# A change to a kernel

A Trainium2 kernel in raw Bass. Each change is traced through the code before it is run; then its result is given, and at the end why.

## The inputs

The reference program's inputs, by name, type and shape:

~~~text
x: float32 [3125, 256]
src: int32 [100000]
dst: int32 [100000]
edge_weight: float32 [100000]
L0_gnn_wq: float32 [256, 256]
L0_gnn_bq: float32 [256]
L0_gnn_wk: float32 [256, 256]
L0_gnn_bk: float32 [256]
L0_gnn_wv: float32 [256, 256]
L0_gnn_bv: float32 [256]
L0_gnn_ws: float32 [256, 256]
L0_gnn_bs: float32 [256]
L0_gnn_we: float32 [1, 1]
L0_gnn_be: float32 [1]
L0_gnn_g1: float32 [256]
L0_gnn_b1: float32 [256]
L0_gnn_g2: float32 [256]
L0_gnn_b2: float32 [256]
L0_gnn_w_ff1: float32 [256, 512]
L0_gnn_b_ff1: float32 [512]
L0_gnn_w_ff2: float32 [512, 256]
L0_gnn_b_ff2: float32 [256]
L0_ffn_router_w: float32 [32, 256]
L0_ffn_router_b: float32 [32]
L0_ffn_W1: float32 [32, 256, 64]
L0_ffn_b1: float32 [32, 64]
L0_ffn_W2: float32 [32, 64, 256]
L0_ffn_b2: float32 [32, 256]
~~~

## The kernel

This version passes the check below. Parts that the changes do not touch are left out, as marked.

~~~python
import concourse.bass as bass
from concourse import mybir
from contextlib import ExitStack
F32 = mybir.dt.float32
F32R = mybir.dt.float32r
BF16 = mybir.dt.bfloat16
I32 = mybir.dt.int32
U32 = mybir.dt.uint32
ALU = mybir.AluOpType
ACT = mybir.ActivationFunctionType
AX = mybir.AxisListType.X
N, D, E = 3125, 256, 100000
# ... lines 13 to 17 left out
P = 128
TILE = 125
NT = N // TILE
KH = D // P
CHUNK = 128
SUB = 2
PC = 8
PP = 98
EROW = PC * CHUNK
# ... lines 27 to 39 left out
SLOTS = NG * GROUP
SBLK = SLOTS // P
LO = 128
ROW = NT * LO
DIST = 5
TABW = 2 * CHUNK + 3 * CHUNK // 2
BIG = 1e30
# ... lines 47 to 51 left out
MJ = MB // 2
# ... lines 53 to 58 left out
SCH = [(c, min(512, ROW - c)) for c in range(0, ROW, 512)]
TRG = [(g, min(4, NT - g)) for g in range(0, NT, 4)]
class Order:
    def __init__(self, eng, sem, per=None):
        self.eng, self.sem, self.per, self.base, self.n = eng, sem, per, 0, 0
    def begin(self, t):
        self.base, self.n = t * self.per, 0
    def end(self):
        assert self.n == self.per, (self.n, self.per)
    def __call__(self, ins, mark=None):
        ins.then_inc(self.sem, 1)
        self.n += 1
        self.eng.wait_ge(self.sem, self.base + self.n)
        if mark is not None:
            self.eng.sem_inc(mark, 1)
def gnn_moe(nc, x, src, dst, edge_weight, wq, bq, wk, bk, wv, bv, ws, bs, we, be, g1, b1, g2, b2,
            w_ff1, b_ff1, w_ff2, b_ff2, router_w, router_b, W1, eb1, W2, eb2, out):
    ctx = ExitStack()
    with ctx:
        def sb(name, shape, dt=F32):
            return ctx.enter_context(nc.sbuf_tensor(name, shape, dt))
        def sem(name):
            return ctx.enter_context(nc.semaphore(name))
        def sem2(name):
            return [sem(name + "0"), sem(name + "1")]
        edge_tab = nc.dram_tensor("edge_tab", [NC, TABW], F32)
        term_rows = nc.dram_tensor("term_rows", [3, SLOTS * SUB, CHUNK], BF16)
        dist_dram = nc.dram_tensor("dist_dram", [DIST, LO], BF16)
# ... lines 87 to 93 stand in the diff
        step_col = sb("step_col", [P, SBLK])
        win_col = sb("win_col", [P, NW // TILE])
# ... lines 96 to 98 left out
        before = sb("before", [P, P])
        node_id = sb("node_id", [P, NT])
        wq_sb = sb("wq_sb", [P, KH, D])
        wk_sb = sb("wk_sb", [P, KH, D])
# ... lines 103 to 116 left out
        row = {k: v[0] for k, v in rows.items()}
        with nc.sbuf_tensor("kT", [P, KH, NT, LO], F32) as kT, nc.sbuf_tensor("tables", [P, KH * ROW], F32) as tables:
            pass
# ... lines 120 to 129 stand in the diff
            at[0] += cols
            assert at[0] <= ARENA, at[0]
            return arena[0:rows_, at[0] - cols:at[0]]
        step_space = at[0]
        w_e, neg_e = view(EROW, PP), view(EROW + 1, PP)
# ... lines 135 to 151 left out
        diag_c, diag_e = s_diag.rearrange("p (b e) -> p b e", b=PS), e_diag.rearrange("p (b e) -> p b e", b=4)
        c_row = view(SLOTS)
# ... lines 154 to 160 stand in the diff
        STAGES = 4
# ... lines 162 to 178 stand in the diff
            for d in shape:
                n *= d
            v = view(n)
# ... lines 182 to 184 left out
        gT, x1T, xfT = two(FF // P, TILE), two(KH, TILE), two(KH, TILE)
        x1c, xf = two(D), two(D)
# ... lines 187 to 194 stand in the diff
        ES, AHEAD, FILL = 8, 5, 6
        EVEN = TILE // 16 * 16
        w1s = V_buf[:, 0:2 * ES * KH * HID].rearrange("p (s c) -> p s c", s=2 * ES)
        w2s = V_buf[:, 2 * ES * KH * HID:2 * ES * (KH * HID + W2_ROW)].rearrange("p (s c) -> p s c", s=2 * ES)
# ... lines 199 to 204 left out
        from_row, to_row = view(MJ).bitcast(U32), view(MJ).bitcast(U32)
# ... lines 206 to 210 left out
        cidx = sb("cidx", [P, SUB, SBLK], U32)
# ... lines 212 to 219 left out
        st1 = wv_sb[0:TILE, 0, 0:6 * NT].rearrange("p (t c) -> p t c", c=6)
        small_at = [0]
        def small(cols):
            small_at[0] += cols
            return wk_sb[0:TILE, 0, small_at[0] - cols:small_at[0]]
        st2, st3 = (small(2 * 6).rearrange("p (s c) -> p s c", s=2) for _ in range(2))
        mv2, mv3 = (small(2 * 2).rearrange("p (s c) -> p s c", s=2) for _ in range(2))
        minus_half = sb("minus_half", [TILE, 1])
        rs2, rs3 = small(2), small(2)
        mean, rstd = sb("mean", [TILE, NT]), sb("rstd", [TILE, NT])
# ... lines 230 to 235 stand in the diff
        XLOADS = 5
        (pads_set, dst_in, edges_in, scal_in, kv_params_in, params_in, pool_ord, consts_set, dist_in, ws_set,
         ones_set) = (sem(n) for n in (
            "pads_set", "dst_in", "edges_in", "scal_in", "kv_params_in", "params_in", "pool_ord", "consts_set",
            "dist_in", "ws_set", "ones_set"))
        dve_mark, pool_mark = sem("dve_mark"), sem("pool_mark")
        dve_ord, diag_set, rows_bc, dist_set = sem("dve_ord"), sem("diag_set"), sem("rows_bc"), sem("dist_set")
        guard_set, val_set, tab_stored = sem("guard_set"), sem("val_set"), sem("tab_stored")
# ... lines 244 to 250 stand in the diff
        excluded, xb_set = sem("excluded"), sem("xb_set")
        h_ready, hT_ps, hT_ready, kq_ps, vs_ps, k_ready, q_ready, vs_ready = (sem(n) for n in (
            "h_ready", "hT_ps", "hT_ready", "kq_ps", "vs_ps", "k_ready", "q_ready", "vs_ready"))
        q_stored = sem2("q_stored")
        rows_in = sem2("rows_in")
        dist_done, x_ready, y_ready, prod_done, sum_ord, sums_ready = (sem(n) for n in (
            "dist_done", "x_ready", "y_ready", "prod_done", "sum_ord", "sums_ready"))
        stored = [sem(f"stored{q}") for q in range(STAGES)]
        q_in, a_in = sem2("q_in"), sem2("a_in")
        k_hi_set, k_split, q_hi_set, q_split = (sem(n) for n in ("k_hi_set", "k_split", "q_hi_set", "q_split"))
        (gidx_set, s_ready, s_used, nmax_set, e_ready, p_ready, front_ord, tr_ready, pt_ready, attn_done, o_used, back_ord,
         x1_ready) = (sem(n) for n in (
            "gidx_set", "s_ready", "s_used", "nmax_set", "e_ready", "p_ready", "front_ord", "tr_ready", "pt_ready",
            "attn_done", "o_used", "back_ord", "x1_ready"))
        (x1s_set, x1n_set, x1b_set, x2s_set, x2_set) = (sem(n) for n in ("x1s_set", "x1n_set", "x1b_set", "x2s_set", "x2_set"))
        st2_set, mv2_set, rs2_set, st3_set, mv3_set, rs3_set = (sem(n) for n in (
            "st2_set", "mv2_set", "rs2_set", "st3_set", "mv3_set", "rs3_set"))
        (x1c_set, x1T_ps, x1T_set, f1_ps, g_set, f2_ps, y2_used, xf_set, xfc_set, xfT_ps, xfT_set, lg_ps,
         lg_set) = (sem(n) for n in (
            "x1c_set", "x1T_ps", "x1T_set", "f1_ps", "g_set", "f2_ps", "y2_used", "xf_set", "xfc_set", "xfT_ps", "xfT_set",
            "lg_ps", "lg_set"))
        (w_made, hot_set, ranks_ps, own_set, placed, ids_ps, rows_set, rows_stored, ones_row, xsT_ps, xsT_set,
# ... lines 273 to 292 stand in the diff
                front(2 * i + 1, 1, i)
                back(2 * i, 0, i)
                front(2 * i + 2, 0, i + 1)
                back(2 * i + 1, 1, i)
# ... lines 297 to 309 left out
        def pipeline(eng, *stages, n=NT, per=2):
            most = max(lag for _, lag in stages)
            begin = -(-(most + per + 1) // per)
            end = n // per
            def at_time(i, r):
                for step, lag in stages:
                    c = r - lag
                    if not (isinstance(i, int) and not 0 <= per * i + c < n):
                        step(per * i + c, c % per, i + c // per)
            for t in range(per * begin):
                at_time(t // per, t % per)
            with eng.Fori(begin, end) as i:
                for r in range(per):
                    at_time(i, r)
            for t in range(per * end, n + most):
                at_time(t // per, t % per)
# ... lines 326 to 352 left out
        def wait_from(eng, s, value):
            if not (isinstance(value, int) and value <= 0):
                eng.wait_ge(s, value)
# ... lines 356 to 375 left out
        def _(sp):
            for i in range(XLOADS):
                c = slice(i * NT // XLOADS, (i + 1) * NT // XLOADS)
                for rows_ in (slice(0, EVEN), slice(EVEN, TILE)):
                    sp.dma_start(V[rows_, c, :], x_t[rows_, c, :]).then_inc(nodes_in[i], 16)
            sp.wait_ge(pads_set, 3)
            whole = E // EROW
            cut = whole // 16 * 16
            for ap, dram, s in ((di, dst, dst_in), (w_e, edge_weight, edges_in), (si, src, edges_in)):
                v = dram[0:whole * EROW].rearrange("(p j) -> p j", j=EROW)
                sp.dma_start(ap[0:cut, 0:EROW], v[0:cut, :]).then_inc(s, 16)
                sp.dma_start(ap[cut:whole, 0:EROW], v[cut:whole, :]).then_inc(s, 16)
                sp.dma_start(ap[whole:whole + 1, 0:E - whole * EROW], dram[whole * EROW:E].unsqueeze(0)).then_inc(s, 16)
# ... lines 389 to 395 left out
            sp.wait_ge(code_set, 1)
            sp.wait_ge(val_set, 1)
# ... lines 398 to 404 stand in the diff
                                 ).then_inc(terms_stored, 16)
            def load_rows(n, s):
                sp.dma_start(dist_rows[2:DIST, s, :], term_rows.ap().rearrange("c i e -> c (i e)")[
                    :, bass.ds(n * LOADW, LOADW)]).then_inc(rows_in[s], 16)
            sp.wait_ge(terms_stored, 16 * SUB * SBLK)
            load_rows(0, 0)
            load_rows(1, 1)
# ... lines 412 to 422 stand in the diff
                    load_rows(2 * i + j // LOADG + 2, j // LOADG)
                sp.wait_ge(sums_ready, g + 1)
                sp.dma_start(adj_v[:, bass.ds(g * GROUP, GROUP), :],
                             stage[0:TILE, j % STAGES, :, :]).then_inc(stored[j % STAGES], 16)
            turns(sp, put)
            for t in range(2, 4):
# ... lines 429 to 439 stand in the diff
                    sp.dma_start(x_all[rows_, c, :], x_t[rows_, c, :]).then_inc(nodes_in[i], 16)
            def put_rows(t, s, u):
                sp.wait_ge(xf_set, t + 1)
                sp.dma_start(rows_t[:, bass.ds(t, 1), 0:D].rearrange("p t d -> p (t d)"), node_tile(xf_all, t)).then_inc(rows_stored, 16)
                sp.dma_start(rows_t[:, bass.ds(t, 1), D:2 * D].rearrange("p t d -> p (t d)"), node_tile(x1, t)).then_inc(rows_stored, 16)
# ... lines 445 to 447 left out
            for j in range(MJ):
                s = j % ES
                if j >= ES:
                    sp.wait_ge(o_ps, j - ES + 1)
                expert = sp.value_load(own_i[2 * j:2 * j + 1, 0:1], min_val=0, max_val=NEXP - 1)
                sp.dma_start(w1s[:, 2 * s, :], w1_v[:, bass.ds(expert, 1), :].rearrange("p e c -> p (e c)")
                             ).then_inc(w_in[s], 16)
                sp.dma_start(w2s[0:XROW, 2 * s, :], w2_v[:, bass.ds(expert, 1), :].rearrange("r e c -> r (e c)")
                             ).then_inc(w_in[s], 16)
            for s in range(ES):
                sp.wait_ge(out_done[s], 16 * (MJ // ES))
        @block.gpsimd
        def _(pool):
            nc.gpsimd.memset(ident[:, :], 0.0).then_inc(pool_ord, 1)
            nc.gpsimd.memset(before[:, :], 1.0).then_inc(pool_ord, 1)
            nc.gpsimd.iota(node_id[:, :], [[TILE, NT]], base=1, channel_multiplier=1,
                           allow_small_or_imprecise_dtypes=True).then_inc(consts_set, 1)
            pool.wait_ge(pool_ord, 2)
            nc.gpsimd.affine_select(out=ident[:, :], in_=ident[:, :], compare_op=ALU.not_equal, fill=1.0, base=0,
                                    pattern=[[-1, P]], channel_multiplier=1).then_inc(consts_set, 1)
            nc.gpsimd.memset(ones[:, :], 1.0).then_inc(consts_set, 1)
            nc.gpsimd.iota(iota_c[:, :], [[1, PS], [PS, PP]], base=0, channel_multiplier=0,
                           allow_small_or_imprecise_dtypes=True).then_inc(consts_set, 1)
            nc.gpsimd.iota(iota_row[:, :], [[1, P]], base=0, channel_multiplier=0,
                           allow_small_or_imprecise_dtypes=True).then_inc(consts_set, 1)
            nc.gpsimd.iota(step_col[:, :], [[P, SBLK]], base=0, channel_multiplier=1,
                           allow_small_or_imprecise_dtypes=True).then_inc(consts_set, 1)
            nc.gpsimd.iota(win_col[:, :], [[TILE, NWB]], base=0, channel_multiplier=1,
# ... lines 476 to 481 stand in the diff
                d = ws_sb[:, k, k * P:(k + 1) * P]
                nc.gpsimd.tensor_tensor(d, d, ident[:, :], ALU.add).then_inc(ws_set, 1)
# ... lines 484 to 487 left out
            for b in range(SBLK):
# ... lines 489 to 495 stand in the diff
            pool.wait_ge(q_stored[0], 16 * (NT // 2 + 1))
            pool.wait_ge(q_stored[1], 16 * (NT // 2))
# ... lines 498 to 501 left out
            def fetch(t, s, u):
# ... lines 503 to 509 stand in the diff
                nc.gpsimd.indirect_dma_start(
                    A_sb[0:TILE, s, :], None, adj.ap()[0:early_rows if isinstance(t, int) and t < 2 else SLOTS * WIN, :],
                    bass.IndirectOffsetOnAxis(ap=gidx[0:TILE, s:s + 1], axis=0)).then_inc(a_in[s], 16)
            each(pool, fetch)
            def ffn_offset(t, s, u):
                pool.wait_ge(x1c_set, t + 1)
                pool.sem_inc(pool_mark, 1)
                nc.gpsimd.tensor_tensor(node_tile(x1, t), node_tile(x1, t), row["bf2"][0:TILE, :], ALU.add).then_inc(x1b_set, 1)
            def norm_offset(t, s, u):
# ... lines 519 to 521 left out
                nc.gpsimd.tensor_tensor(node_tile(x_all, t), node_tile(x_all, t), row["b2"][0:TILE, :], ALU.add).then_inc(xb_set, 1)
# ... lines 523 to 539 left out
            for j in range(-AHEAD, MJ):
                g = j + AHEAD
                if g < MJ:
# ... lines 543 to 549 stand in the diff
                                                 ys[:, j % ES, :], None, bounds_check=N - 1, oob_is_err=False
                                                 ).then_inc(out_done[j % ES], 16)
        @block.scalar
        def _(act):
# ... lines 554 to 558 left out
            act.wait_ge(consts_set, NCONST)
            nc.scalar.mul(bqs_col[:, :], bq_col[:, :], SCALE).then_inc(q_ready, 1)
            act.wait_ge(stats_set, 1)
            def n_norm(t, s, u):
                wait_from(act, hT_ps, t - 1)
                nc.scalar.activation(h[:, s, :], node_tile(V, t), ACT.Identity, bias=nmr[:, bass.ds(t, 1)],
                                     scale=rstd[:, bass.ds(t, 1)]).then_inc(h_ready, 1)
            def n_front(t, s, u):
                act.wait_ge(hT_ps, t + 1)
                wait_from(act, vs_ps, t - 1)
                nc.scalar.copy(hT[:, s, :, :], bank[2 + s][:, 0:KH * TILE].rearrange("p (k t) -> p k t", k=KH)).then_inc(hT_ready, 1)
            def n_back(t, s, u):
# ... lines 571 to 577 left out
                wait_from(act, q_stored[s], 16 * u)
                for m in range(KH):
                    ins = nc.scalar.activation(qs[:, s, m, :], bank[4 + s][:, (KH + m) * TILE:(KH + m + 1) * TILE], ACT.Identity,
                                               bias=bqs_col[:, m:m + 1], scale=SCALE)
# ... lines 582 to 591 stand in the diff
                step(2 * i + 1, 1, i, i + 1)
            act.wait_ge(stats_set, 2)
            with act.Fori(1, KV_FIRST) as i:
# ... lines 595 to 609 left out
            def query_parts(t, s, u):
                act.wait_ge(q_in[s], 16 * (u + 1))
                wait_from(act, s_ready, len(SCH) * (t - 1))
                nc.scalar.copy(q_hi[:, s, :, :], qT[:, s, :, :]).then_inc(q_hi_set, 1)
            act.wait_ge(terms_stored, 16 * SUB * SBLK)
            def columns(g, j, i):
# ... lines 616 to 618 left out
                for k in range(GC):
                    i = g * GC + k
                    ins = nc.scalar.activation(Ys[:, q, k, :], bank[2 + s][:, k * LO:(k + 1) * LO], ACT.Relu,
                                               scale=nval_tab[:, bass.ds(i, 1)])
                ins.then_inc(y_ready, 1)
            turns(act, columns)
# ... lines 625 to 632 stand in the diff
                nc.scalar.copy(k_hi[:, :, j, :], kT[:, :, j, :]).then_inc(k_hi_set, 1)
# ... lines 634 to 643 stand in the diff
                            act.wait_ge(nmax_set, t_next + 1)
                        exps(t_next, 1 - s, g - 1)
                if t_next is not None:
                    exps(t_next, 1 - s, len(SCH) - 1)
            assert len(TRG) == len(SCH)
            act.wait_ge(k_ready, NT)
            act.wait_ge(sums_ready, NG)
            for t in range(2):
# ... lines 652 to 657 stand in the diff
            for t in range(2):
                weights(t, t, t + 1, 0)
            with act.Fori(1, NT // 2 - 1) as i:
# ... lines 661 to 665 left out
            def f_pick(t, s, u):
                act.wait_ge(x1n_set, t + 1)
                wait_from(act, x1T_ps, t - 1)
                nc.scalar.copy(x1c[0:TILE, s, :], node_tile(x1, t)).then_inc(x1c_set, 1)
            def f_copy(t, s, u):
                act.wait_ge(x1T_ps, t + 1)
                wait_from(act, f1_ps, t - 1)
                nc.scalar.copy(x1T[:, s, :, :], bank[s][:, 0:KH * TILE].rearrange("p (k t) -> p k t", k=KH)).then_inc(x1T_set, 1)
# ... lines 674 to 720 left out
        def _(dve):
# ... lines 722 to 748 left out
            def st_tile(st, t):
                return st[:, bass.ds(t, 1), :].rearrange("p t c -> p (t c)")
# ... lines 751 to 758 left out
            for part in ((0,), range(1, XLOADS)):
# ... lines 760 to 763 left out
                t0, t1 = part[0] * NT // XLOADS, (part[-1] + 1) * NT // XLOADS
# ... lines 765 to 847 left out
                od(V_.tensor_copy(c_row[:, c:c + n], bank[c // 512][:, 0:n]))
            od(V_.memset(keep_tab[:, 0:1], 0.0))
# ... lines 850 to 856 stand in the diff
            dve.wait_ge(tab_set, SBLK)
            dve.wait_ge(terms_stored, 16 * SUB * SBLK)
            def query_rest(t, s, u):
                dve.wait_ge(q_hi_set, t + 1)
                V_.tensor_tensor(q_lo[:, s, :, :], qT[:, s, :, :], q_hi[:, s, :, :].bitcast(F32), ALU.subtract).then_inc(q_split, 1)
# ... lines 862 to 871 left out
            def sums(g, j, i):
# ... lines 873 to 875 left out
                for k in range(GROUP):
# ... lines 877 to 885 left out
                    else:
                        ins = V_.scalar_tensor_tensor(stage[0:TILE, q, k, :], prev,
                                                      keep_tab[0:TILE, bass.ds(g * GROUP + k, 1)], ps, ALU.mult, ALU.add)
                    ins.then_inc(sum_ord if k < GROUP - 1 else sums_ready, 1)
                    if not (isinstance(i, int) and i == TURNS - 1 and j > BODY - STAGES):
# ... lines 891 to 897 stand in the diff
                j = slice(c // LO, (c + n) // LO)
                dve.wait_ge(k_hi_set, b + 1)
                V_.tensor_tensor(k_lo[:, :, j, :], kT[:, :, j, :], k_hi[:, :, j, :].bitcast(F32), ALU.subtract).then_inc(k_split, 1)
            def exclude(t, s, u):
                dve.wait_ge(a_in[s], 16 * (u + 1))
                wait_from(dve, tr_ready, len(TRG) * (t - 1))
                V_.tensor_scalar(Z[0:TILE, s, :], A_sb[0:TILE, s, :], 0.0, -BIG, ALU.is_equal, ALU.mult).then_inc(excluded, 1)
            def guard(t, s, u):
                f_ord.begin(t)
                dve.wait_ge(excluded, t + 1)
                for b, (c, n) in enumerate(SCH):
                    dve.wait_ge(s_ready, len(SCH) * t + b + 1)
                    dve.sem_inc(dve_mark, 1)
                    V_.tensor_tensor_reduce(out=Z[0:TILE, s, c:c + n], in0=bank[b % 4][0:TILE, 0:n], in1=Z[0:TILE, s, c:c + n],
                                            scale=1.0, scalar=-BIG, op0=ALU.add, op1=ALU.max,
                                            accum_out=mx[:, b:b + 1]).then_inc(s_used, 1)
                dve.wait_ge(s_used, len(SCH) * (t + 1))
# ... lines 915 to 937 stand in the diff
                query_rest(t, t, 0)
            for b in range(len(SCH)):
                key_rest(b)
# ... lines 941 to 956 stand in the diff
                v = node_tile(x1, t)
                dve.wait_ge(x1s_set, t + 1)
                V_.scalar_tensor_tensor(v, v, rstd[:, bass.ds(t, 1)], row["b1"][0:TILE, :], ALU.mult, ALU.add).then_inc(x1n_set, 1)
            def y2_sum(t, s, u):
                dve.wait_ge(f2_ps, t + 1)
                dve.wait_ge(x1b_set, t + 1)
                V_.tensor_tensor(node_tile(x1, t), bank[4 + s][0:TILE, 0:D], node_tile(x1, t), ALU.add).then_inc(y2_used, 1)
            def y2_stats(t, s, u):
                dve.wait_ge(y2_used, t + 1)
                dve.sem_inc(dve_mark, 1)
                V_.bn_stats(st2[:, s, :], node_tile(x1, t)).then_inc(st2_set, 1)
            def y2_var(t, s, u):
                dve.wait_ge(st2_set, t + 1)
                dve.sem_inc(dve_mark, 1)
                V_.bn_aggr(mv2[:, s, :], st2[:, s, :]).then_inc(mv2_set, 1)
            def x2_scale(t, s, u):
                v = node_tile(x1, t)
                dve.wait_ge(rs2_set, 2 * t + 2)
                V_.scalar_tensor_tensor(v, v, mv2[:, s, 0:1], row["g2"][0:TILE, :], ALU.subtract, ALU.mult).then_inc(x2s_set, 1)
# ... lines 976 to 1075 left out
        def _(pe):
            mm = nc.tensor.matmul
# ... lines 1078 to 1163 left out
            def front(t, s, u):
                pe.wait_ge(q_split, t + 1)
                for b, (c, n) in enumerate(SCH):
                    ahead = len(SCH) - 4
                    wait_from(pe, s_used, len(SCH) * t + (b - 3 if b >= 4 else min(b + 1 - ahead, 0)))
                    if isinstance(t, int) and t == 0:
                        pe.wait_ge(k_split, b + 1)
                    j = slice(c // LO, (c + n) // LO)
                    parts = [(q, v, k) for k in range(KH) for q, v in ((q_hi, k_hi), (q_hi, k_lo), (q_lo, k_hi))]
                    for i, (q, v, k) in enumerate(parts):
                        ins = mm(bank[b % 4][0:TILE, 0:n], q[:, s, k, :], v[:, k, j, :].rearrange("p j l -> p (j l)"),
                                 start=(i == 0), stop=(i == len(parts) - 1))
# ... lines 1176 to 1190 stand in the diff
                    ins.then_inc(tr_ready, 1)
                    if g:
                        weigh(g - 1)
# ... lines 1194 to 1200 stand in the diff
                pe.wait_ge(x1c_set, t + 1)
                wait_from(pe, x1T_set, t - 1)
# ... lines 1203 to 1217 left out
            def r_tr(t, s, u):
# ... lines 1219 to 1221 left out
                transposed(xf[0:TILE, s, :] if picked else node_tile(xf_all, t), bank[6 + s]).then_inc(xfT_ps, 1)
# ... lines 1223 to 1237 left out
            for i in range(XLOADS):
                pe.wait_ge(placed, i + 1)
                for t in range(i * NT // XLOADS, (i + 1) * NT // XLOADS):
                    ins = mm(bank[4][:, 0:2 * MJ], in_slot[:, t, :], in_tile[:, t, :], start=(t == 0), stop=(t == NT - 1))
# ... lines 1242 to 1248 stand in the diff
                ins.then_inc(xsT_ps, 1)
            def e_1(j, s, u):
                pe.wait_ge(xsT_set, j + 1)
                pe.wait_ge(w_in[s], 64 * (u + 1))
# ... lines 1253 to 1288 left out
~~~

## The check

Each version is built for the chip and then run in the instruction-level simulator with its race detector on. The run must end, and the outputs must be finite and agree with the reference within bounds. A version can fail by a data race, a semaphore race, a deadlock, NaN or inf, wrong values, a read of memory that it has not written, or a refusal by the build. The simulator fills memory that was never written with NaN and refuses most reads of bytes that still belong to an earlier tile.

## Change 1, to the kernel above

~~~diff
--- before.py
+++ after.py
@@ -87,7 +87,8 @@
         adj = nc.dram_tensor("adj", [SLOTS * WIN, ROW], F32)
         rows_dram = nc.dram_tensor("rows_dram", [N, 2 * D], F32)
         w_dram = nc.dram_tensor("w_dram", [NEXP, XROW, W2_ROW], F32)
-        q_dram = nc.dram_tensor("q_dram", [NT, P, KH * TILE], F32)
+        q_dram = nc.dram_tensor("q_dram", [NT, P, KH * TILE + D], F32)
+        y_dram = nc.dram_tensor("y_dram", [N, D], F32)
         ident = sb("ident", [P, P])
         ones = sb("ones", [P, P])
         iota_row = sb("iota_row", [P, P])
@@ -120,10 +121,14 @@
         k_lo = sb("k_lo", [P, KH, NT, LO], F32R)
         k_hi = sb("k_hi", [P, KH, NT, LO], F32R)
         q_hi, q_lo = sb("q_hi", [P, 2, KH, TILE], F32R), sb("q_lo", [P, 2, KH, TILE], F32R)
-        V_buf = sb("V", [P, NT * D])
+        with nc.sbuf_tensor("V", [P, NT * D], F32) as V_buf, nc.sbuf_tensor("late", [P, NT * D], F32) as late:
+            pass
+        v_parts = sb("v_parts", [P, 2, NT * D], F32R)
         V = V_buf[0:TILE, :].rearrange("p (t d) -> p t d", d=D)
-        x1 = sb("x1", [TILE, NT, D])
+        x1 = kT[:, :, :, :].rearrange("p k j l -> p (k j l)")[0:TILE, :].rearrange("p (t d) -> p t d", d=D)
         ARENA = 19050
+        with (nc.sbuf_tensor("p_hi", [P, 2, 4, TILE], F32R) as p_hi, nc.sbuf_tensor("p_lo", [P, 2, 4, TILE], F32R) as p_lo):
+            pass
         arena = sb("arena", [P, ARENA])
         at = [0]
         def view(cols, rows_=P):
@@ -154,7 +159,10 @@
         code_tab, nval_tab = (tables[:, i * SLOTS * SUB:(i + 1) * SLOTS * SUB] for i in range(2))
         keep_tab = tables[:, 2 * SLOTS * SUB:2 * SLOTS * SUB + SLOTS]
         h = view(2 * D, TILE).rearrange("p (s d) -> p s d", s=2)
-        hT, qs = (view(2 * KH * TILE).rearrange("p (s k t) -> p s k t", s=2, k=KH) for _ in range(2))
+        hT = view(2 * KH * TILE).rearrange("p (s k t) -> p s k t", s=2, k=KH)
+        out_rows = view(2 * (KH * TILE + D)).rearrange("p (s c) -> p s c", s=2)
+        qs = out_rows[:, :, 0:KH * TILE].rearrange("p s (k t) -> p s k t", k=KH)
+        skip_out = out_rows[:, :, KH * TILE:KH * TILE + D]
         win_of = view(TILE, TILE)
         pick = view(WIN * TILE, TILE).rearrange("p (q m) -> p q m", q=WIN)
         at[0] = step_space
@@ -162,17 +170,19 @@
         Xs = view(STAGES * GC * TILE).rearrange("p (s k m) -> p s k m", s=STAGES, k=GC)
         Ys = view(STAGES * GC * LO).rearrange("p (s k l) -> p s k l", s=STAGES, k=GC)
         stage = view(STAGES * GROUP * LO).rearrange("p (s k l) -> p s k l", s=STAGES, k=GROUP)
+        sums_end = at[0]
         assert at[0] <= SBLK * SUB * TABW
         at[0] = SBLK * SUB * TABW
         LOADW = LOADG * GC * CHUNK
         dist_rows = view(LOADW)[0:DIST, :].bitcast(BF16).rearrange("p (s c) -> p s c", s=2)
         assert at[0] <= edges_end
         step_end = at[0]
-        at[0] = 0
-        PT = view(2 * NT * TILE).rearrange("p (s j d) -> p s j d", s=2, j=NT)
+        assert 2 * 2 * 4 * TILE <= sums_end
+        at[0] = sums_end
         Z = view(2 * ROW).rearrange("p (s c) -> p s c", s=2)
+        assert at[0] >= step_end
         A_sb = view(2 * ROW).rearrange("p (s c) -> p s c", s=2)
-        assert at[0] - 2 * ROW >= step_end
+        skip_in, y_out = (view(2 * D, TILE).rearrange("p (s c) -> p s c", s=2) for _ in range(2))
         at[0] = 0
         def two(*shape):
             n = 2
@@ -187,8 +197,7 @@
         x_all = tables[0:TILE, 0:NT * D].rearrange("p (t d) -> p t d", d=D)
         xf_all = x_all
         RT = NT * NEXP
-        k_flat = kT[:, :, :, :].rearrange("p k j l -> p (k j l)")
-        lg, work, hot32, total, upto, fresh = (k_flat[:, i * RT:(i + 1) * RT] for i in range(6))
+        lg, work, hot32, total, upto, fresh = (late[:, i * RT:(i + 1) * RT] for i in range(6))
         hot = hot32.bitcast(BF16)[:, 0:RT]
         by_tile = lambda ap: ap.rearrange("p (t e) -> p t e", e=NEXP)
         by_exp = lambda ap: ap.rearrange("p (e t) -> p e t", t=NT)
@@ -230,6 +239,7 @@
         var, dif = sb("var", [TILE, NT]), sb("dif", [TILE, NT])
         nmr = tables[0:TILE, KH * ROW - 7 * NT:KH * ROW - 6 * NT]
         mx, mxr, nmax, den, rden = (small(n) for n in (8, 1, 2, 2, 2))
+        den_parts = small(2 * len(SCH)).rearrange("p (s c) -> p s c", s=2)
         has = small(2)
         yt = ws_sb[0:TILE, 0, :]
         bank = [ctx.enter_context(nc.psum_tensor(f"bank{i}", [P, 512], F32)) for i in range(8)]
@@ -244,7 +254,7 @@
         terms_stored = sem("terms_stored")
         code_set, idx_set, rel_set, tabT_done, tab_set, keep_set = (sem(n) for n in (
             "code_set", "idx_set", "rel_set", "tabT_done", "tab_set", "keep_set"))
-        gath_in = [sem(f"gath_in{b}") for b in range(SBLK)]
+        slot_in = [sem(f"slot_in{b}") for b in range(SBLK)]
         last_set, spread_ps, arow_set = (sem(n) for n in ("last_set", "spread_ps", "arow_set"))
         stats_set = sem("stats_set")
         nodes_in = [sem(f"nodes_in{i}") for i in range(XLOADS)]
@@ -273,20 +283,28 @@
          hid_ps, hid_set, o_ps, ys_set) = (sem(n) for n in (
             "w_made", "hot_set", "ranks_ps", "own_set", "placed", "ids_ps", "rows_set", "rows_stored", "ones_row",
             "xsT_ps", "xsT_set", "hid_ps", "hid_set", "o_ps", "ys_set"))
-        xs_in, w_in, out_done = ([sem(f"{n}{q}") for q in range(ES)] for n in ("xs_in", "w_in", "out_done"))
+        w_in, out_done = ([sem(f"{n}{q}") for q in range(ES)] for n in ("w_in", "out_done"))
+        skip_got, y_stored = sem2("skip_got"), sem2("y_stored")
+        y_got = [sem(f"y_got{i}") for i in range(3)]
+        p_split = sem("p_split")
+        EDGE_ROWS = 16 * SUB
         NWB = NW // TILE
-        NCONST = 9
+        NCONST = 10
         x_t = x.rearrange("(t p) d -> p t d", p=TILE)
         rows_t = rows_dram.ap().rearrange("(t p) c -> p t c", p=TILE)
         w1_v = W1.rearrange("e (p k) h -> p e (k h)", k=KH)
         w2_v = w_dram.ap().rearrange("e r c -> r e c")
         adj_v = adj.ap().rearrange("(s d) (h l) -> (d h) s l", d=WIN, l=LO)
         q_v = q_dram.ap().rearrange("t p c -> p t c")
+        y_v = y_dram.ap().rearrange("(t p) d -> p t d", p=TILE)
         edge_tab_v = edge_tab.ap().rearrange("(p k) c -> p k c", k=PC)
         def node_tile(v, t):
             return v[:, bass.ds(t, 1), :].rearrange("p t d -> p (t d)")
         R_LAG = 7
         KV_FIRST = 7
+        Y_PARTS = ((0, 5), (5, 14), (14, NT - 3))
+        V_PARTS = [slice(i * NT // 5 * D, (i + 1) * NT // 5 * D) for i in range(5)]
+        assert SBLK == ES
         SPREAD_AT, ROWS_AT, COUNTS_AT = 4, 10, 11
         def skewed(eng, front, back, pause=None):
             def pair(i):
@@ -398,7 +416,7 @@
             for rows_ in (slice(0, cut), slice(cut, PP)):
                 sp.dma_start(edge_tab_v[rows_, :, :], tab_e[rows_, :, :]).then_inc(tab_stored, 16)
             for b in range(SBLK):
-                sp.wait_ge(gath_in[b], 16 * SUB)
+                sp.wait_ge(slot_in[b], 16 * SUB)
                 for u in range(SUB):
                     sp.dma_start(term_rows.ap().rearrange("c (i u) e -> i c u e", u=SUB)[b * P:(b + 1) * P, :, u, :],
                                  gath[:, b, u, 2 * CHUNK:TABW].bitcast(BF16).rearrange("p (c e) -> p c e", c=3)
@@ -412,11 +430,19 @@
             def load_q(t, s, u):
                 wait_from(sp, q_split, t - 1)
                 sp.dma_start(qT[:, s, :, :].rearrange("p k t -> p (k t)"),
-                             q_v[:, bass.ds(t, 1), :].rearrange("p t c -> p (t c)")).then_inc(q_in[s], 16)
+                             q_v[:, bass.ds(t, 1), 0:KH * TILE].rearrange("p t c -> p (t c)")).then_inc(q_in[s], 16)
+            def load_skip(t):
+                if t >= 2:
+                    sp.wait_ge(o_used, t - 1)
+                sp.dma_start(skip_in[:, t % 2, :], q_v[0:TILE, t, KH * TILE:KH * TILE + D]).then_inc(skip_got[t % 2], 16)
+            def store_y(t):
+                sp.wait_ge(x1_ready, t + 1)
+                sp.dma_start(y_v[:, t, :], y_out[:, t % 2, :]).then_inc(y_stored[t % 2], 16)
             sp.wait_ge(q_stored[0], 16 * (NT // 2 + 1))
             sp.wait_ge(q_stored[1], 16 * (NT // 2))
             for t in range(2):
                 load_q(t, t, 0)
+                load_skip(t)
             def put(g, j, i):
                 if j % LOADG == LOADG - 2 and not (isinstance(i, int) and i == TURNS - 1):
                     sp.wait_ge(dist_done, g + 2)
@@ -429,11 +455,19 @@
                 load_q(t, t % 2, t // 2)
                 for dst_ap, src_ap in w_parts[2 * (t - 2):2 * (t - 1)]:
                     sp.dma_start(dst_ap, src_ap, allow_slow_non_contiguous=True).then_inc(w_made, 16)
-            with sp.Fori(2, NT // 2) as i:
-                load_q(2 * i, 0, i)
-                load_q(2 * i + 1, 1, i)
-            load_q(NT - 1, 0, NT // 2)
+            load_q(4, 0, 2)
+            for t in range(NT - 3):
+                load_skip(t + 2)
+                store_y(t)
+                if t + 5 < NT:
+                    load_q(t + 5, (t + 5) % 2, (t + 5) // 2)
+            load_skip(NT - 1)
             sp.wait_ge(s_ready, len(SCH) * NT)
+            for i, (t0, t1) in enumerate(Y_PARTS):
+                for s in range(2):
+                    sp.wait_ge(y_stored[s], 16 * ((t1 + 1 - s) // 2))
+                for rows_ in (slice(0, EVEN), slice(EVEN, TILE)):
+                    sp.dma_start(x1[rows_, t0:t1, :], y_v[rows_, t0:t1, :]).then_inc(y_got[i], 16)
             for i in range(XLOADS):
                 c = slice(i * NT // XLOADS, (i + 1) * NT // XLOADS)
                 for rows_ in (slice(0, EVEN), slice(EVEN, TILE)):
@@ -476,6 +510,8 @@
                            allow_small_or_imprecise_dtypes=True).then_inc(consts_set, 1)
             nc.gpsimd.memset(kT[:, :, :, TILE:LO], 0.0).then_inc(consts_set, 1)
             nc.gpsimd.memset(minus_half[:, :], -0.5).then_inc(consts_set, 1)
+            pool.wait_ge(consts_set, NCONST - 1)
+            nc.gpsimd.memset(skip_out[TILE // 32 * 32:P, :, :], 0.0).then_inc(consts_set, 1)
             pool.wait_ge(kv_params_in, 16 * len(first_params))
             pool.wait_ge(consts_set, NCONST)
             for k in range(KH):
@@ -489,7 +525,7 @@
                 for u in range(SUB):
                     nc.gpsimd.indirect_dma_start(
                         gath[:, b, u, :], None, edge_tab.ap()[:, :],
-                        bass.IndirectOffsetOnAxis(ap=cidx[:, u, b:b + 1], axis=0)).then_inc(gath_in[b], 16)
+                        bass.IndirectOffsetOnAxis(ap=cidx[:, u, b:b + 1], axis=0)).then_inc(slot_in[b], 16)
             nc.gpsimd.memset(dist_rows[0:2, :, :], 1.0).then_inc(ones_set, 1)
             pool.wait_ge(arow_set, 1)
             pool.wait_ge(keep_set, 1)
@@ -503,7 +539,7 @@
                 if isinstance(t, int) and t == 2:
                     for q in range(STAGES):
                         pool.wait_ge(stored[q], 16 * (NG // STAGES))
-                wait_from(pool, p_ready, t - 1)
+                wait_from(pool, p_ready, len(SCH) * (t - 1))
                 nc.gpsimd.tensor_copy(gidx[0:TILE, s:s + 1], arow[0:TILE, bass.ds(t, 1)]).then_inc(gidx_set, 1)
                 pool.wait_ge(gidx_set, t + 1)
                 pool.sem_inc(pool_mark, 1)
@@ -543,7 +579,7 @@
                     if g >= ES:
                         pool.wait_ge(ys_set, g - ES + 1)
                     nc.gpsimd.indirect_dma_start(xs[:, g % ES, :], None, rows_dram.ap()[:, :],
-                                                 bass.IndirectOffsetOnAxis(ap=from_row[:, g:g + 1], axis=0)).then_inc(xs_in[g % ES], 16)
+                                                 bass.IndirectOffsetOnAxis(ap=from_row[:, g:g + 1], axis=0)).then_inc(slot_in[g % ES], 16)
                 if j >= 0:
                     pool.wait_ge(ys_set, j + 1)
                     nc.gpsimd.indirect_dma_start(out[:, :], bass.IndirectOffsetOnAxis(ap=to_row[:, j:j + 1], axis=0),
@@ -582,10 +618,10 @@
                 ins.then_inc(q_ready, 1)
                 act.wait_ge(vs_ps, t + 1)
                 nc.scalar.copy(node_tile(V, t), bank[6 + s][0:TILE, 0:D])
-                nc.scalar.copy(node_tile(x1, t), bank[6 + s][0:TILE, D:2 * D]).then_inc(vs_ready, 1)
+                nc.scalar.copy(skip_out[0:TILE, s, :], bank[6 + s][0:TILE, D:2 * D]).then_inc(vs_ready, 1)
                 act.wait_ge(q_ready, t + 2)
-                act.dma_start(q_v[:, bass.ds(t, 1), :].rearrange("p t c -> p (t c)"),
-                              qs[:, s, :, :].rearrange("p k t -> p (k t)")).then_inc(q_stored[s], 16)
+                act.wait_ge(vs_ready, t + 1)
+                act.dma_start(q_v[:, bass.ds(t, 1), :].rearrange("p t c -> p (t c)"), out_rows[:, s, :]).then_inc(q_stored[s], 16)
             step = staged(n_norm, n_front, n_back)
             def turn_of_nodes(i):
                 step(2 * i, 0, i, i)
@@ -625,8 +661,7 @@
             def exps(t, s, b):
                 c, n = SCH[b]
                 ins = nc.scalar.activation(Z[0:TILE, s, c:c + n], Z[0:TILE, s, c:c + n], ACT.Exp, bias=nmax[:, s:s + 1])
-                if b == len(SCH) - 1:
-                    ins.then_inc(e_ready, 1)
+                ins.then_inc(e_ready, 1)
             def key_parts(b):
                 c, n = SCH[b]
                 j = slice(c // LO, (c + n) // LO)
@@ -634,10 +669,9 @@
             def weights(t, s, t_next, u):
                 if not (isinstance(t, int) and t + 2 >= NT):
                     query_parts(t + 2, s, u + 1)
-                wait_from(act, attn_done, t - 1)
                 for g, (j, n) in enumerate(TRG):
                     act.wait_ge(tr_ready, len(TRG) * t + g + 1)
-                    nc.scalar.copy(PT[0:TILE, s, j:j + n, :], bank[4 + g % 2][0:TILE, 0:n * TILE].rearrange(
+                    nc.scalar.copy(p_hi[0:TILE, (s + g) % 2, 0:n, :], bank[4 + g % 2][0:TILE, 0:n * TILE].rearrange(
                         "p (n d) -> p n d", n=n)).then_inc(pt_ready, 1)
                     if t_next is not None and g:
                         if g == 1:
@@ -652,6 +686,9 @@
                 query_parts(t, t, 0)
             for b in range(len(SCH)):
                 key_parts(b)
+            act.wait_ge(vs_ready, NT)
+            for c in V_PARTS:
+                nc.scalar.copy(v_parts[0:TILE, 1, c], V_buf[0:TILE, c]).then_inc(k_hi_set, 1)
             act.wait_ge(nmax_set, 1)
             for b in range(len(SCH)):
                 exps(0, 0, b)
@@ -850,7 +887,7 @@
             V_.tensor_tensor(keep_tab[:, 1:SLOTS], c_row[:, 1:SLOTS], c_row[:, 0:SLOTS - 1],
                              ALU.subtract).then_inc(keep_set, 1)
             for b in range(SBLK):
-                dve.wait_ge(gath_in[b], 16 * SUB)
+                dve.wait_ge(slot_in[b], 16 * SUB)
                 codes = gath[:, b, :, 0:CHUNK]
                 V_.tensor_scalar_add(codes, codes, wneg[:, b:b + 1]).then_inc(rel_set, 1)
             dve.wait_ge(keep_set, 1)
@@ -891,7 +928,7 @@
                         one_hot(g + STAGES - 1, (q - 1) % STAGES, k)
             turns(dve, sums)
             f_ord = Order(dve, front_ord, 1)
-            b_ord = Order(dve, back_ord, 6)
+            b_ord = Order(dve, back_ord, 8)
             dve.wait_ge(params_in, 16 * len(params))
             def key_rest(b):
                 c, n = SCH[b]
@@ -915,23 +952,61 @@
                 f_ord(V_.tensor_reduce(mxr[:, :], mx[:, 0:len(SCH)], AX, ALU.max))
                 V_.tensor_scalar(nmax[:, s:s + 1], mxr[:, :], -1.0, SHIFT, ALU.mult, ALU.add).then_inc(nmax_set, 1)
                 f_ord.end()
-            def weigh(t, s, u):
-                dve.wait_ge(e_ready, t + 1)
-                V_.tensor_tensor_reduce(out=Z[0:TILE, s, :], in0=Z[0:TILE, s, :], in1=A_sb[0:TILE, s, :], scale=1.0,
-                                        scalar=0.0, op0=ALU.mult, op1=ALU.add, accum_out=den[:, s:s + 1]).then_inc(p_ready, 1)
+            def weigh(t, s, b):
+                c, n = SCH[b]
+                dve.wait_ge(e_ready, len(SCH) * t + b + 1)
+                V_.tensor_tensor_reduce(out=Z[0:TILE, s, c:c + n], in0=Z[0:TILE, s, c:c + n], in1=A_sb[0:TILE, s, c:c + n],
+                                        scale=1.0, scalar=0.0, op0=ALU.mult, op1=ALU.add,
+                                        accum_out=den_parts[:, s, b:b + 1]).then_inc(p_ready, 1)
+            def weight_rest(t, s, g):
+                j, n = TRG[g]
+                dve.wait_ge(pt_ready, len(TRG) * t + g + 1)
+                slot = (s + g) % 2
+                V_.tensor_tensor(p_lo[0:TILE, slot, 0:n, :], bank[4 + g % 2][0:TILE, 0:n * TILE].rearrange(
+                    "p (n d) -> p n d", n=n), p_hi[0:TILE, slot, 0:n, :].bitcast(F32), ALU.subtract).then_inc(p_split, 1)
+            def value_rest(i):
+                c = V_PARTS[i]
+                dve.wait_ge(k_hi_set, len(SCH) + i + 1)
+                V_.tensor_tensor(v_parts[0:TILE, 0, c], V_buf[0:TILE, c], v_parts[0:TILE, 1, c].bitcast(F32),
+                                 ALU.subtract).then_inc(k_split, 1)
+            def mix(t, s, u):
+                LAG = 2
+                for g in range(len(TRG)):
+                    weight_rest(t, s, g)
+                    if g >= LAG and not (isinstance(t, int) and t + 1 >= NT):
+                        weigh(t + 1, 1 - s, g - LAG)
+                    if g == LAG and not (isinstance(t, int) and t + 2 >= NT):
+                        query_rest(t + 2, s, u + 1)
+                if not (isinstance(t, int) and t + 1 >= NT):
+                    for b in range(len(SCH) - LAG, len(SCH)):
+                        weigh(t + 1, 1 - s, b)
+            def first_weigh(t, s, u):
+                if isinstance(t, int) and t == 0:
+                    for i in range(len(V_PARTS)):
+                        value_rest(i)
+                    for b in range(len(SCH)):
+                        weigh(0, 0, b)
             def back(t, s, u):
+                late_tile = isinstance(t, int) and t >= NT - 3
                 b_ord.begin(t)
-                dve.wait_ge(p_ready, t + 1)
+                dve.wait_ge(p_ready, len(SCH) * (t + 1))
+                b_ord(V_.tensor_reduce(den[:, s:s + 1], den_parts[:, s, :], AX, ALU.add))
                 b_ord(V_.tensor_scalar(has[:, s:s + 1], den[:, s:s + 1], 0.0, None, ALU.is_gt))
                 b_ord(V_.tensor_scalar_max(rden[:, s:s + 1], den[:, s:s + 1], 1e-37))
                 b_ord(V_.reciprocal(rden[:, s:s + 1], rden[:, s:s + 1]))
                 dve.wait_ge(attn_done, t + 1)
-                V_.scalar_tensor_tensor(yt[:, :], bank[6 + s][0:TILE, 0:D], rden[:, s:s + 1], node_tile(x1, t),
+                dve.wait_ge(skip_got[s], 16 * (u + 1))
+                b_ord(V_.scalar_tensor_tensor(yt[:, :], bank[6 + s][0:TILE, 0:D], rden[:, s:s + 1], skip_in[:, s, :],
+                                              ALU.mult, ALU.add))
+                V_.scalar_tensor_tensor(yt[:, :], bank[6 + s][0:TILE, D:2 * D], rden[:, s:s + 1], yt[:, :],
                                         ALU.mult, ALU.add).then_inc(o_used, 1)
                 dve.wait_ge(o_used, t + 1)
                 b_ord(V_.scalar_tensor_tensor(yt[:, :], row["bv"][0:TILE, :], has[:, s:s + 1], yt[:, :], ALU.mult, ALU.add))
-                b_ord(V_.tensor_tensor(node_tile(x1, t), yt[:, :], row["bs"][0:TILE, :], ALU.add), dve_mark)
-                b_ord(V_.bn_stats(st_tile(st1, t), node_tile(x1, t)))
+                if not late_tile:
+                    wait_from(dve, y_stored[s], 16 * u)
+                y = node_tile(x1, t) if late_tile else y_out[:, s, :]
+                b_ord(V_.tensor_tensor(y, yt[:, :], row["bs"][0:TILE, :], ALU.add), dve_mark)
+                b_ord(V_.bn_stats(st_tile(st1, t), y))
                 dve.sem_inc(x1_ready, 1)
                 b_ord.end()
             for t in range(2):
@@ -941,16 +1016,16 @@
             def early_statistics(t, s, u):
                 if isinstance(t, int) and t == NT - 1:
                     statistics(st1, 0, NT - 2)
-            def later_query_rest(t, s, u):
-                if not (isinstance(t, int) and t < 2):
-                    query_rest(t, s, u)
-            pipeline(dve, (guard, 1), (back, 3), (early_statistics, 2), (later_query_rest, 0), (weigh, 1), (exclude, 0))
+            pipeline(dve, (guard, 1), (first_weigh, 1), (mix, 2), (exclude, 0), (back, 3), (early_statistics, 2))
             od(V_.memset(hid[HID:XROW, :, :], 1.0))
             dve.sem_inc(ones_row, 1)
             def x1_scale(t, s, u):
                 v = node_tile(x1, t)
                 if isinstance(t, int) and t == 3:
                     statistics(st1, NT - 2, NT)
+                for i, (t0, t1) in enumerate(Y_PARTS):
+                    if isinstance(t, int) and t == min(t0, 13):
+                        dve.wait_ge(y_got[i], 32)
                 V_.scalar_tensor_tensor(v, v, mean[:, bass.ds(t, 1)], row["g1"][0:TILE, :], ALU.subtract, ALU.mult).then_inc(
                     x1s_set, 1)
             def x1_offset(t, s, u):
@@ -1176,15 +1251,22 @@
                     ins.then_inc(s_ready, 1)
             def back(t, s, u):
                 wait_from(pe, o_used, t - 1)
-                pe.wait_ge(p_ready, t + 1)
                 def weigh(g):
                     j0, n = TRG[g]
-                    pe.wait_ge(pt_ready, len(TRG) * t + g + 1)
+                    pe.wait_ge(p_split, len(TRG) * t + g + 1)
+                    slot = (s + g) % 2
                     for j in range(j0, j0 + n):
-                        ins = mm(bank[6 + s][0:TILE, 0:D], PT[0:TILE, s, j, :], V[:, j, :], start=(j == 0), stop=(j == NT - 1))
+                        c = slice(j * D, (j + 1) * D)
+                        whole = (bank[6 + s][0:TILE, 0:2 * D], p_hi[0:TILE, slot, j - j0, :], v_parts[0:TILE, :, c])
+                        rest = (bank[6 + s][0:TILE, D:2 * D], p_lo[0:TILE, slot, j - j0, :], v_parts[0:TILE, 1, c])
+                        for o, w, v in ((whole, rest) if j == 0 else (rest, whole)):
+                            ins = mm(o, w, v, start=(j == 0 and o is whole[0]), stop=(j == NT - 1 and o is whole[0]))
                     return ins
+                if isinstance(t, int) and t == 0:
+                    pe.wait_ge(k_split, len(SCH) + len(V_PARTS))
                 for g, (j0, n) in enumerate(TRG):
-                    wait_from(pe, pt_ready, len(TRG) * t + (g - 1 if g >= 2 else 0))
+                    pe.wait_ge(p_ready, len(SCH) * t + g + 1)
+                    wait_from(pe, p_split, len(TRG) * t + (g - 1 if g >= 2 else 0))
                     for j in range(n):
                         ins = tr(bank[4 + g % 2][0:TILE, j * TILE:(j + 1) * TILE],
                                  Z[0:TILE, s, (j0 + j) * LO:(j0 + j) * LO + TILE], ident[0:TILE, 0:TILE])
@@ -1194,7 +1276,7 @@
                 weigh(len(TRG) - 1).then_inc(attn_done, 1)
             skewed(pe, front, back)
             pe.wait_ge(s_used, len(SCH) * NT)
-            pe.wait_ge(pt_ready, len(TRG) * NT)
+            pe.wait_ge(p_split, len(TRG) * NT)
             pe.wait_ge(o_used, NT)
             pe.wait_ge(params_in, 16 * len(params))
             def f_tr(t, s, u):
@@ -1242,7 +1324,7 @@
             ins.then_inc(ids_ps, 1)
             pe.wait_ge(rows_set, 1)
             def e_tr(j, s, u):
-                pe.wait_ge(xs_in[s], 16 * (u + 1))
+                pe.wait_ge(slot_in[s], EDGE_ROWS + 16 * (u + 1))
                 wait_from(pe, xsT_set, j - 1)
                 for k in range(KH):
                     ins = tr(bank[j_bank(0, s)][:, k * P:(k + 1) * P], xs[:, s, k:D:KH], ident[:, :])
~~~

### Trace

1. Hunks in order.
   - `q_dram` rows grow to 506 columns (250 of q, 256 of skip); `y_dram` is new.
   - `V` and `late` are freed, so `v_parts` covers both; `x1` moves onto `kT`; `p_hi`/`p_lo` share the arena's start.
   - `out_rows` holds `qs` and `skip_out`. `PT` goes; `Z` and `A_sb` move; `skip_in` and `y_out` are new.
   - Router scratch moves to `late`; `den_parts` has two slots of 7 columns.
   - Semaphores: `gath_in` and `xs_in` become `slot_in`; `skip_got`, `y_stored`, `y_got`, `p_split` are new; NCONST is 10.
   - SP: skip loads, y stores, an unrolled load loop, x1 reloads. Pool: a new memset, `p_ready` in units of 7.
   - ACT: skip copy, `e_ready` per chunk, copies to `p_hi` and `v_parts`.
   - DVE: `weigh` per chunk, `weight_rest`, `value_rest`, `mix`, a new `back`, a new stage order, `y_got` waits.
   - PE: split matmuls in banks 6/7, `p_split` waits, `slot_in` offset.

2. Sizes. ROW = 25*128 = 3200, so SCH has 7 chunks (six of 512, one of 128). TRG has 7 groups (six of 4, one of 1). SBUF: `late` adds 25600 B a partition, and separate `x1` of 25600 B disappears; `v_parts` is exactly V plus `late`. Net zero. `step_space = at[0]` is 0. GC and GROUP are left out, so the arena total cannot be formed; asserts guard it.

3. Constants. Increments of `consts_set` before the new memset: node_id, affine_select, ones, iota_c, iota_row, step_col, win_col, kT, minus_half = 9. The wait for `NCONST - 1` is 9 and the memset makes 10. It covers partitions 96 to 127; ACT writes 0 to 124 afterwards, behind `act.wait_ge(consts_set, NCONST)`. The 128-row store therefore reads written bytes.

4. Does the skip copy race with its store? `wait_from(act, q_stored[s], 16 * u)` stands before the writes, and `act.wait_ge(vs_ready, t + 1)` before the DMA. Closed.

5. Does `x1` on `kT` destroy `k_lo` while PE reads it? Tiles 0 to 21 go through `y_out` and return after `sp.wait_ge(s_ready, len(SCH) * NT)`. Tile 22 is written in `back(22)` at time 25, and guard(24), earlier in that same time step, waits for all 175 `s_ready` counts. Ordered.

6. y stores. `y_stored[0]` gets tiles 0,2,..,20 (11), `y_stored[1]` tiles 1,..,21 (11). For t1 = 5 the waits are 48 and 32; for t1 = 22 both are 176. `back` waits `16 * u` before it reuses `y_out`, so no two stores share a semaphore in flight.

7. SP loop as a possible deadlock. load_q(5) comes after store_y(0), which needs back(0) at time 3; q tile 5 is first needed by mix(3) at time 5. Tiles 2 to 4 are loaded before. No cycle here.

8. PE banks. For j = 0, `whole` starts bank 6+s over all 512 columns, then `rest` adds in D:2D; later j never starts. That is one `first_mm` per group, as the Trainium skill's PSUM page asks. Group g's transposes in bank 4+g%2 wait for `p_split` 7t+g-1, so `weight_rest(g-2)` has left the bank.

9. `p_hi` slots alternate: s=0 gives 0,1,0,1,0,1,0 and the next tile starts at 1. ACT's write of a group waits for its transposes, issued on PE behind the weigh that read that slot two groups earlier; the skill's TensorE page has matmuls complete in program order. Sound.

10. `value_rest` waits `k_hi_set` 8 to 12, ACT makes 7 + 5, and PE waits `k_split` 12 in back(0). `V` becomes `v_parts[:, 0]` in place after ACT's copy. This agrees.

11. The DVE stage order is now `(guard, 1), (first_weigh, 1), (mix, 2), (exclude, 0), (back, 3)`. `at_time` runs the stages in the listed order. At time r: guard(r-1), mix(r-2), exclude(r), back(r-3). Inside mix(r-2) stands `weigh(t + 1, 1 - s, g - LAG)`, which is weigh(r-1). Tiles r-1 and r-3 have the same parity. Does weigh(r-1) overwrite what back(r-3) needs?

12. Time 3 by hand. mix(1) has s = 1, so it issues weigh(2, 0, 0) to weigh(2, 0, 6), each with `accum_out=den_parts[:, s, b:b + 1]` and s = 0. Then exclude(3), then back(0) with s = 0: `b_ord(V_.tensor_reduce(den[:, s:s + 1], den_parts[:, s, :], AX, ALU.add))`. Tile 0's partial sums were written at time 1 by `first_weigh`, and nothing reads them before time 3. They are gone. The old order put back before weigh, so `den[:, s]` was safe; the new order reverses them with still only two slots.

13. Is that read even ordered after the writes it meets? back(0) waits `dve.wait_ge(p_ready, len(SCH) * (t + 1))` = 7. The last writes, weigh(2, 0, 6), raise `p_ready` to 21. Another wait between could cover it: exclude(3) waits `a_in`, whose fetch(3) waits `p_ready` 7*(3-1) = 14, tiles 0 and 1 only; its `tr_ready` count is 14 too. Neither reaches 15 to 21. So the reduce reads `den_parts` columns with no wait on their writer.

14. Does one engine's queue excuse it? The skill's VectorE page says the drain between two Vector instructions does not make a same-engine read-after-write safe and that AWS's compiler treats one as needing a semaphore. The kernel's `Order` class waits after every DVE step passed to it for this reason.

15. A middle trip repeats it: at time 10, mix(8) writes slot 1 for tile 9, then back(7) reads slot 1 behind a wait of 56, while tile 9's counts run to 70. Tiles 23 and 24 escape, since mix(24) issues no weigh.

16. Remaining places. `slot_in` starts at 32 after the edge gathers, matching `EDGE_ROWS`. Whether tile 13 of `x1_scale` is still a Python int depends on a left-out pipeline call; no fault is claimed.

17. Weighing. The overwritten denominators are certain on every schedule: tile t is divided by tile t+2's sum, which would be finite and wrong. Before those values are compared, the unordered DVE read of `den_parts` in back(0) behind a wait of only 7 is met in the run itself. The forecast is a data race on `den_parts`, with wrong values next in line should the detector accept DVE's own order.

Verdict before the run: it fails with a data race (chance of passing: 4 in 100).

### Result

The version failed with a data race.

~~~text
RaceCondition: Single-core race (core 0)
READ(wk_sb) without proper synchronization with prior op WRITE(wk_sb) which is DVE instruction #2356, but this READ is only synchronized with DVE instructions through #2355.
Prior Instruction I-6153 : DVE TENSOR_TENSOR_REDUCE wait:S[e_ready]>=17 out=[dt.float32@arena_set+6096:[[19050, 125], [1, 512]], dt.float32@wk_sb_set+53:[[512, 125], [1, 1]]] in=[dt.float32@arena_set+6096:[[19050, 125], [1, 512]], dt.float32@arena_set+12496:[[19050, 125], [1, 512]], 0, 1] isa_opcode=174 verify=True op_name=TENSOR_TENSOR_REDUCE rd1_en=True subdim=0 shape=CustomDveShape.TTSS imm2=0.0 row=2 perf_max=0 stateful=False 
Current Instruction I-6170 : DVE TensorReduce wait:S[p_ready]>=7 out=[dt.float32@wk_sb_set+47:[[512, 125], [1, 1]]] in=[dt.float32@wk_sb_set+51:[[512, 125], [1, 7]]] op=AluOpType.add axis=AxisListType.X  update:S[back_ord]++1
~~~

## Trying a fix

Steps 11 to 13 found it: instruction 6153, waiting `e_ready` 17, is weigh(2, 0, 2), writing column 53; instruction 6170 is back(0)'s reduce, reading columns 51 to 57 behind `p_ready` 7. `back` must precede `mix`, so that each slot is read before tile t+2 overwrites it.

~~~diff
--- before.py
+++ after.py
@@ -1017,5 +1017,5 @@
                 if isinstance(t, int) and t == NT - 1:
                     statistics(st1, 0, NT - 2)
-            pipeline(dve, (guard, 1), (first_weigh, 1), (mix, 2), (exclude, 0), (back, 3), (early_statistics, 2))
+            pipeline(dve, (guard, 1), (first_weigh, 1), (back, 3), (mix, 2), (exclude, 0), (early_statistics, 2))
             od(V_.memset(hid[HID:XROW, :, :], 1.0))
             dve.sem_inc(ones_row, 1)
~~~

At time r, back(r-3) now reads its slot before mix(r-2) issues weigh(r-1), and `b_ord` waits for the reduce. No cycle appears: guard(r-1) already needs front(r-1), which PE issues after back(r-3), and the skip and y transfers depend on earlier steps only. guard(24) still precedes back(22)'s write over `k_lo`. The main risk is a second fault in the later reloads or left-out stages. Chance of passing: 83 in 100.

The patched version passed the check.

The pass confirms that moving `back` ahead of `mix` and `exclude` removes the fault; the patched version was not run on a chip. It cures the fault: each tile's seven partial sums are reduced before tile t+2 reuses their slot. It gives up only the queue order that placed `mix(r-2)` and `exclude(r)` ahead of the waits of `back(r-3)`. The other hunks passed together, so none is proven alone.

## Why change 1 failed

The rule is the code's: two slots hold two tiles, so a sum must be read before tile t+2 overwrites it. The detector objects to the missing wait.

Before the change, `(back, 3)` stood ahead of `(weigh, 1)` in the `pipeline` call, and that order protected `den[:, s:s + 1]`.

Tile 2's chunks 0 and 1 are likely covered through `p_split`: PE's transposes for tile 1, group 6 wait for 7+6-1 = 12, which is `weight_rest` of group 4, issued just before chunk 2's `weigh`.

A chip is harmed too (not run): the Trainium skill's PSUM page makes VectorE's queue strict FIFO, so tile 0 would be divided by tile 2's sum.

The trace in hindsight. Steps 11 to 13 decided it. Step 13 is false in "Neither reaches 15 to 21", and its "So the reduce reads `den_parts` columns with no wait on their writer" is too wide, since it holds only for columns 2 to 6: the trace counted `a_in` and `tr_ready` but missed `p_split` 12 behind `tr_ready`, which covers tile 2's chunks 0 and 1. The message leaves the writer of column 2 uncovered; columns 3 to 6 follow by issue order.

The wrong values of steps 12 and 17 come from the same overwrite and were not shown by the failing run; the patched version agrees with the reference. Step 16 left tile 13 of `x1_scale` open on an omitted call. The pass shows no fault there, but the call itself stays unseen.

To carry over. When a change splits or reorders stages of a software pipeline, run one time step by hand in listed order and check, for each two-slot scratch buffer, that the reader of tile t comes before the writer of tile t+2. Check too that a wait before the read, its own or one that reaches it through another engine, covers the last writer of what it reads.
